# A change to a kernel

A Trainium2 kernel in raw Bass. Each change is traced through the code before it is run; then its result is given, and at the end why.

## The inputs

From the reference program:

~~~python
kernel_name = 'mk_adj_ffn_d4_adj_r2_8b2232'
~~~

The reference program's inputs, by name, type and shape:

~~~text
x: float32 [64, 128, 128]
adj: float32 [64, 128, 128]
L0_gnn_W_rel: float32 [128, 128]
L0_gnn_b_rel: float32 [128]
L0_gnn_W_root: float32 [128, 128]
L0_gnn_ln_gamma: float32 [128]
L0_gnn_ln_beta: float32 [128]
L0_ffn_U_i: float32 [128, 128]
L0_ffn_V_i: float32 [128, 128]
L0_ffn_b_i: float32 [128]
L0_ffn_U_f: float32 [128, 128]
L0_ffn_V_f: float32 [128, 128]
L0_ffn_b_f: float32 [128]
L0_ffn_U_c: float32 [128, 128]
L0_ffn_V_c: float32 [128, 128]
L0_ffn_b_c: float32 [128]
L0_ffn_U_o: float32 [128, 128]
L0_ffn_V_o: float32 [128, 128]
L0_ffn_b_o: float32 [128]
L1_gnn_weight: float32 [256, 128]
L1_gnn_bias: float32 [128]
L1_ffn_Wr: float32 [128, 8]
L1_ffn_br: float32 [8]
L1_ffn_W1: float32 [8, 128, 256]
L1_ffn_b1: float32 [8, 256]
L1_ffn_W2: float32 [8, 256, 128]
L1_ffn_b2: float32 [8, 128]
L1_ffn_gamma: float32 [128]
L1_ffn_beta: float32 [128]
L2_gnn_Wq: float32 [128, 128]
L2_gnn_Wk: float32 [128, 128]
L2_gnn_Wv: float32 [128, 128]
L2_gnn_Wo: float32 [128, 128]
L2_gnn_bo: float32 [128]
L2_ffn_Wr: float32 [128, 8]
L2_ffn_W1s: float32 [128, 512]
L2_ffn_b1s: float32 [512]
L2_ffn_W2s: float32 [512, 128]
L2_ffn_b2s: float32 [128]
L2_ffn_W1p: float32 [8, 128, 512]
L2_ffn_b1p: float32 [8, 512]
L2_ffn_W2p: float32 [8, 512, 128]
L2_ffn_b2p: float32 [8, 128]
L3_gnn_weight: float32 [128, 128]
L3_gnn_bias: float32 [128]
L3_ffn_router_w: float32 [32, 128]
L3_ffn_router_b: float32 [32]
L3_ffn_W1: float32 [32, 128, 32]
L3_ffn_b1: float32 [32, 32]
L3_ffn_W2: float32 [32, 32, 128]
L3_ffn_b2: float32 [32, 128]
~~~

## The kernel

This version passes the check below. Parts that the changes do not touch are left out, as marked.

~~~python
import concourse.bass as bass
from concourse import mybir
from contextlib import ExitStack
FP32 = mybir.dt.float32
INT32 = mybir.dt.int32
UINT32 = mybir.dt.uint32
ALU = mybir.AluOpType
ACT = mybir.ActivationFunctionType
AX = mybir.AxisListType
P = 128
B, T, H = 64, 128, 128
G = 4
NG = B // G
# ... lines 14 to 20 left out
HD = H // HEADS
HP = 32
HC = P // HP
NC = HEADS // HC
E2, F2 = 8, 512
C2 = F2 // P
# ... lines 27 to 47 left out
def in_turn(n, parts):
    depth = max(lag for lag, _ in parts)
    for j in range(n + depth):
        for lag, emit in parts:
            if 0 <= j - lag < n:
                emit(j - lag)
def unrolled(n, parts):
    in_turn(n, [(lag, lambda i, emit=emit: emit(i, i % 2, i // 2)) for lag, emit in parts])
def reused(eng, sem, i, lag, per=1):
    if isinstance(i, int) and i < lag:
        return
    eng.wait_ge(sem, (i - (lag - 1)) * per)
def program(nc, a, out):
    ctx = ExitStack()
    with ctx:
# ... lines 63 to 68 left out
        def lb(name, shape, dt=FP32):
            return layers[0].enter_context(nc.sbuf_tensor(name, shape, dt))
# ... lines 71 to 76 left out
        def sems(phase, names):
            release()
            held.extend(nc.alloc_semaphore(name=f"{phase}_{n}") for n in names.split())
            return type("Signals", (), dict(zip(names.split(), held)))
        X = sb("X", [P, B * H])
        AT = sb("AT", [P, B * T])
        FEAT = sb("FEAT", [P, B * T])
        AUX = sb("AUX", [P, B * T + B])
        EXP = sb("EXP", [P, 6144])
        BANKS = ctx.enter_context(nc.psum_tensor("BANKS", [P, 8, 512], FP32))
        PS = [BANKS[:, k, :] for k in range(8)]
        ident = sb("ident", [P, P])
        ones = sb("ones", [P, P])
# ... lines 90 to 94 left out
        MV = sb("MV", [P, 2, G, 2])
        RS = sb("RS", [P, 2, 5, G])
# ... lines 97 to 107 left out
        POS = sb("POS", [P, 2, B], INT32)
# ... lines 109 to 111 left out
        def tile(t, k):
            return t[:, k * T:(k + 1) * T]
# ... lines 114 to 133 left out
        def inverse_deviation(pool, i, par, mv, rs, s_mv, s_var, s_rstd):
            pool.wait_ge(s_mv, i + 1)
            pool.tensor_tensor(rs[:, par, 0, :], mv[:, par, :, 1], epsilon[:], ALU.add).then_inc(s_var, 1)
            pool.wait_ge(s_var, i + 1)
            pool.tensor_tensor(rs[:, par, 1, :], rs[:, par, 0, :], mhalf[:], ALU.pow).then_inc(s_rstd, 1)
# ... lines 139 to 161 left out
            def _(sp):
                weight("rel", [H, H], a["L0_gnn_W_rel"], sp, load0)
                weight("root", [H, H], a["L0_gnn_W_root"], sp, load0)
                weight("g0", [H, 1], column(a["L0_gnn_ln_gamma"]), sp, load0)
                weight("be0", [H, 1], column(a["L0_gnn_ln_beta"]), sp, load0)
                weight("b0", [H, 1], column(a["L0_gnn_b_rel"]), sp, load0)
# ... lines 168 to 177 left out
            def _(sp):
                def load(i, par, half):
                    reused(sp, s.adjT_ps, i, 2)
                    sin = (s.in0, s.in1)[par]
                    sp.dma_start(STAGE[:, par].rearrange("p (b j) -> p b j", b=G), dgroup(adj_v, i)).then_inc(sin, 16)
                    sp.dma_start(cols(X, i).rearrange("p (b j) -> p b j", b=G), dgroup(x_v, i)).then_inc(sin, 16)
                pipelined(sp, NG, [(0, load)])
# ... lines 185 to 253 left out
                def xT(i, par, half):
                    pe.wait_ge(s.xn2, i + 1)
                    reused(pe, s.xT, i, 1)
                    transpose4(pe, PS[5], WE[:, par], s.x_ps)
# ... lines 258 to 276 left out
                def xT(i, par, half):
                    act.wait_ge(s.x_ps, i + 1)
                    dst = FEAT_v[:, G * i:G * i + G, :] if isinstance(i, int) else FEAT_v[:, bass.ds(i * G, G), :]
                    act.copy(dst, PS[5].rearrange("p (b t) -> p b t", b=G)).then_inc(s.xT, 1)
# ... lines 281 to 298 left out
            def _(sp):
                for gate in "cio":
                    sp.dma_start(wr["U" + gate][:], a["L0_ffn_U_" + gate]).then_inc(s.w, 16)
                    sp.dma_start(wr["V" + gate][:], a["L0_ffn_V_" + gate]).then_inc(s.w, 16)
                    sp.dma_start(wr["b" + gate][:], column(a["L0_ffn_b_" + gate])).then_inc(s.w, 16)
            @block.gpsimd
            def _(pool):
                pool.memset(HS[:, 0:B], 0.0).then_inc(s.zero, 1)
                pool.memset(cell[:, 1, :], 0.0).then_inc(s.zero, 1)
# ... lines 308 to 379 left out
        with nc.Block() as block:
# ... lines 381 to 385 left out
                def load(i, par, half):
                    reused(sp, s.adjT_ps, i, 2)
                    sp.dma_start(STAGE[:, par].rearrange("p (b j) -> p b j", b=G),
                                 dgroup(adj_v, i)).then_inc((s.in0, s.in1)[par], 16)
                pipelined(sp, NG, [(0, load)])
            @block.gpsimd
            def _(pool):
# ... lines 393 to 396 left out
                def dev(i, par, half):
                    inverse_deviation(pool, i, par, MV, RS, s.mv, s.var, s.rstd)
# ... lines 399 to 444 left out
                def xT(i, par, half):
                    pe.wait_ge(s.xn, i + 1)
                    reused(pe, s.xT, i, 1)
                    transpose4(pe, PS[2], WA[:, par], s.x_ps)
# ... lines 449 to 479 left out
                def xT(i, par, half):
                    act.wait_ge(s.x_ps, i + 1)
                    reused(act, s.conv, i, 2)
                    act.copy(WB[:, par], PS[2]).then_inc(s.xT, 1)
# ... lines 484 to 533 left out
            def _(pool):
                pool.iota(PIDX1[:], [[0, 1]], base=0, channel_multiplier=1, allow_small_or_imprecise_dtypes=True
                          ).then_inc(s.pidx, 1)
# ... lines 537 to 554 left out
            def _(act):
                act.wait_ge(s.nm, 1)
                act.activation(R[:, 2, :], R[:, 0, :], ACT.Exp, bias=c1[:, 0:1], accum_out=c1[:, 1:2]).then_inc(s.e, 1)
                act.wait_ge(s.nm2, 1)
                act.activation(R[:, 8, :], R[:, 6, :], ACT.Exp, bias=c1[:, 2:3], accum_out=c1[:, 3:4]).then_inc(s.e2, 1)
                act.wait_ge(s.d, 1)
                act.activation(R[:, 11, 1:2], R[:, 11, 0:1], ACT.Exp).then_inc(s.ed, 1)
# ... lines 562 to 630 left out
        with nc.Block() as block:
            @block.sync
            def _(sp):
                def load(i):
                    reused(sp, s.h_ps, i, R_W1)
                    for k in range(2):
                        e = sp.value_load(EIDX[:, 2 * i + k:2 * i + k + 1]).with_bounds(min_val=0, max_val=E1 - 1)
                        sp.dma_start(W1S[:, i % R_W1, k, :], a["L1_ffn_W1"][bass.ds(e, 1)].rearrange("o d f -> (o d) f")
                                     ).then_inc(s_w[i % R_W1], 16)
                in_turn(B, [(0, load)])
            @block.gpsimd
            def _(pool):
# ... lines 643 to 650 left out
                def dev(i):
                    par = i % 2
                    pool.wait_ge(s.mv, i + 1)
                    pool.tensor_tensor(RSB[:, par, 0, 0:1], MVB[:, par, 0, 1:2], epsilon[:, 0:1], ALU.add).then_inc(s.var, 1)
                    pool.wait_ge(s.var, i + 1)
                    pool.tensor_tensor(RSB[:, par, 1, 0:1], RSB[:, par, 0, 0:1], mhalf[:, 0:1], ALU.pow).then_inc(s.rstd, 1)
# ... lines 657 to 659 left out
            def _(pe):
                def up(i):
# ... lines 662 to 668 left out
                def down(i):
# ... lines 670 to 683 left out
            def _(act):
                def gelu(i):
                    act.wait_ge(s.h_ps, i + 1)
                    reused(act, s.y_ps, i, 2)
                    for k in range(2):
                        for c in range(C1):
                            last = act.activation(tile(HB[:, i % 2], k * C1 + c), tile(PS[i % 2], k * C1 + c), ACT.Gelu,
                                                  bias=BT1[:, c, 2 * i + k:2 * i + k + 1])
# ... lines 692 to 729 left out
        with nc.Block() as block:
            @block.sync
            def _(sp):
# ... lines 733 to 738 left out
                for tile_at in range(HC):
                    for chunk in range(NC):
                        h = HC * (tile_at % 2) + 2 * chunk + tile_at // 2
                        at = HP * tile_at + HD * chunk
                        sp.dma_start(WoP[at:at + HD, :], a["L2_gnn_Wo_T"][h * HD:(h + 1) * HD, :]).then_inc(s.w, 16)
            @block.gpsimd
            def _(pool):
                pool.memset(WqP[:], 0.0).then_inc(s.zero, 1)
                pool.memset(WkP[:], 0.0).then_inc(s.zero, 1)
                def dev(i, par, half):
                    inverse_deviation(pool, i, par, MV, RS, s.mv, s.var, s.rstd)
# ... lines 750 to 770 left out
                def xT(i, par, half):
                    pe.wait_ge(s.xn, i + 1)
                    reused(pe, s.xT, i, 1)
                    transpose4(pe, PS[0], WA[:, par], s.x_ps)
# ... lines 775 to 784 left out
                def xT(i, par, half):
                    act.wait_ge(s.x_ps, i + 1)
                    reused(act, s.keep, i, 2)
                    reused(act, s.v_ps, i, 2)
                    act.copy(WB[:, par], PS[0]).then_inc(s.xT, 1)
# ... lines 790 to 797 left out
        VP = EXP[:, 4 * SW:4 * SW + 2 * HEADS * HP].rearrange("p (a h d) -> p a h d", a=2, h=HEADS)
# ... lines 799 to 804 left out
        NEGMAX = lb("NEGMAX", [P, 2, HEADS])
        with nc.Block() as block:
            @block.gpsimd
            def _(pool):
# ... lines 809 to 814 left out
                def vp(i, par, half):
                    reused(pool, s.pv, i, 2)
                    at = VP[:, par].rearrange("p (c k m) d -> p c k m d", c=2, k=2)
# ... lines 818 to 873 left out
            def _(act):
# ... lines 875 to 878 left out
                def exps(i, par, half):
                    reused(act, s.pT, i, 2, 2)
                    for k in range(2):
                        act.wait_ge(s.top, 2 * i + k + 1)
                        for n in range(4):
                            j, c = 2 * k + n // 2, n % 2
                            last = act.activation(tile(EXS[:, par], 4 * k + n), tile(PS[j], c), ACT.Exp,
                                                  bias=NEGMAX[:, par, 4 * k + n:4 * k + n + 1])
# ... lines 887 to 889 left out
            def _(v):
                def tops(i, par, half):
                    reused(v, s.ex, i, 2, 2)
                    for k in range(2):
                        v.wait_ge(s.score, 2 * i + k + 1)
                        v.tensor_reduce(NEGMAX[:, par, 4 * k:4 * k + 4].rearrange("p (j c) -> p j c", j=2),
                                        BANKS[:, 2 * k:2 * k + 2, 0:NC * T].rearrange("p j (c t) -> p j c t", c=NC),
                                        AX.X, ALU.max, negate=True).then_inc(s.top, 1)
                def weigh(i, par, half):
                    reused(v, s.pv, i, 2)
                    for k in range(2):
                        v.wait_ge(s.pT, 2 * i + k + 1)
                        adj = cols(AT, i, T).unsqueeze(1).to_broadcast([P, 4, T])
# ... lines 903 to 906 left out
                    v.wait_ge(s.pv, i + 1)
                    v.reciprocal(INV[:, par], DEN).then_inc(s.inv, 1)
                    v.wait_ge(s.inv, i + 1)
                    reused(v, s.y, i, 2)
                    v.tensor_tensor(OT[:, par], NUM, INV[:, par], ALU.mult).then_inc(s.ot, 1)
                def add(i, par, half):
                    v.wait_ge(s.y, i + 1)
# ... lines 914 to 921 stand in the diff
        IDX = lb("IDX", [P, 2, G, 8], UINT32)
        IDXG = lb("IDXG", [P, 2, G, 2])
        TH = lb("TH", [P, 2, 2, G])
        OH = lb("OH", [P, NG, G, 2, E2])
        PFA = lb("PFA", [P, NG, G, 2])
        MR = lb("MR", [P, 4, G, E2])
        MS = lb("MS", [P, E2])
        CAR = lb("CAR", [P, 4, E2])
        RB = lb("RB", [P, G, E2])
        PP = lb("PP", [P, G, 2, E2])
        EBASE = lb("EBASE", [P, G, E2])
        UPPER = lb("UPPER", [P, P])
        b1_2 = lb("b1_2", [P, C2])
        B1P = lb("B1P", [E2, F2])
        B2BC = lb("B2BC", [P, E2, H])
        B2SH = lb("B2SH", [P, H])
        ROW2 = H + 1
        R_SEND = 7
        s_sent = (s.sent0, s.sent1, s.sent2, s.sent3, s.sent4, s.sent5, s.sent6)
        OUTBOX = FEAT[:, 0:R_SEND * 2 * G * ROW2].rearrange("p (a n k w) -> p a n k w", a=R_SEND, n=2, k=G)
        OUTBOX_I = FEAT[:, 0:R_SEND * 2 * G * ROW2].bitcast(INT32).rearrange("p (a n k w) -> p a n k w", a=R_SEND, n=2, k=G)
        W1_2 = AUX[:, 0:E2 * F2].rearrange("p (e f) -> p e f", e=E2)
        IDS = lb("IDS", [P, 2, B], INT32)
        W2_2 = AUX[:, E2 * F2:2 * E2 * F2].rearrange("p (c d) -> p c d", d=H)
        W1_sh, W2_sh = WC[:, 0], WC[:, 1].rearrange("p (c d) -> p c d", d=H)
        XTS = [ring[:, k] for ring in (WA, WB, WD) for k in range(2)] + [EXP[:, 4096 + k * GW:4096 + (k + 1) * GW] for k in range(4)]
        R_XT = len(XTS)
        HSH = EXP[:, 0:2 * C2 * GW].rearrange("p (a n) -> p a n", a=2)
        CAP2 = B * T + P
        NONE2 = lb("NONE2", [P, H + 2 * E2])
        ROWS2 = E2 * CAP2 + E2 * P
        sent2 = nc.dram_tensor("scratch_sent2", (ROWS2, ROW2), FP32, kind="Internal").ap()
        NT2 = 2 * B * T // P + E2
# ... lines 955 to 961 stand in the diff
                sp.dma_start(W1_sh, a["L2_ffn_W1s"]).then_inc(load_sh, 16)
                sp.dma_start(W2_sh, a["L2_ffn_W2s"].rearrange("(c p) d -> p c d", p=P)).then_inc(load_sh, 16)
                sp.dma_start(b1_2[:], a["L2_ffn_b1s_T"]).then_inc(load_sh, 16)
                sp.dma_start(W1_2, a["L2_ffn_W1p"].rearrange("e d f -> d e f")).then_inc(load_e2, 16)
                sp.dma_start(W2_2, a["L2_ffn_W2p"].rearrange("e (c p) d -> p (e c) d", p=P)).then_inc(load_e2, 16)
                sp.dma_start(B1P[:], a["L2_ffn_b1p"]).then_inc(load_e2, 16)
                sp.dma_start(B2BC[:].rearrange("p e d -> p (e d)"),
                             a["L2_ffn_b2p"].rearrange("e d -> (e d)").partition_broadcast(P)).then_inc(load_e2, 16)
                sp.dma_start(B2SH[:], a["L2_ffn_b2s"].partition_broadcast(P)).then_inc(load_e2, 16)
                sp.wait_ge(s.ctab, 4)
# ... lines 972 to 1000 stand in the diff
                    pe.wait_ge(s.xn, i + 1)
                    reused(pe, s.xT, i, 1)
                    for k in range(G):
                        last = pe.transpose(tile(PS[0], k), OUTBOX[:, i % R_SEND, 0, k, 0:H], ident[:])
                    last.then_inc(s.x_ps, 1)
                def logits(i):
                    pe.wait_ge(s.xT, i + 1)
                    reused(pe, s.lg, i, 1)
                    for k in range(G):
                        last = pe.matmul(PS[1][:, k * E2:(k + 1) * E2], tile(XTS[i % R_XT], k), wr2[:], start=True, stop=True)
                    last.then_inc(s.lg_ps, 1)
                def up(i):
                    if i == 0:
                        pe.wait_ge(load_sh, 3 * 16)
                    for c in range(C2):
                        u = i * C2 + c
                        reused(pe, s.gelu, u, 2)
                        pe.matmul(PS[2 + c % 2], W1_sh[:, c * P:(c + 1) * P], XTS[i % R_XT], start=True, stop=True
                                  ).then_inc(s.h_ps, 1)
                def down(i):
# ... lines 1021 to 1027 left out
                def rank(i):
                    pe.wait_ge(s.m, i + 1)
                    if i:
                        pe.wait_ge(s.car, i)
                        pe.wait_ge(s.rb, i)
                    dst = PS[6][:, 0:G * E2]
                    pe.matmul(dst, UPPER[:], MR[:, i % 4].rearrange("p g e -> p (g e)"), start=True, stop=False, skip_group_check=True)
                    for k in range(G - 1):
                        rest = MR[:, i % 4, k, :].unsqueeze(1).to_broadcast([P, G - 1 - k, E2])
                        pe.matmul(PS[6][:, (k + 1) * E2:G * E2].rearrange("p (g e) -> p g e", e=E2), ones[:], rest,
                                  start=False, stop=False, skip_group_check=True)
                    before = CAR[:, i % 4, :].unsqueeze(1).to_broadcast([P, G, E2])
                    pe.matmul(dst.rearrange("p (g e) -> p g e", e=E2), ones[:], before,
                              start=False, stop=True, skip_group_check=True).then_inc(s.rk, 1)
# ... lines 1042 to 1047 stand in the diff
                    act.wait_ge(s.x_ps, i + 1)
                    reused(act, s.h_ps, i, R_XT, C2)
                    act.copy(XTS[i % R_XT], PS[0]).then_inc(s.xT, 1)
                def twin(i):
                    act.wait_ge(s.xn, i + 1)
                    act.copy(OUTBOX[:, i % R_SEND, 1, :, 0:H], OUTBOX[:, i % R_SEND, 0, :, 0:H]).then_inc(s.twin, 1)
                def gelu(i):
                    if i == 0:
                        act.wait_ge(load_sh, 3 * 16)
                    reused(act, s.y, i, 2)
                    for c in range(C2):
                        act.wait_ge(s.h_ps, i * C2 + c + 1)
                        act.activation(HSH[:, i % 2, c * GW:(c + 1) * GW], PS[2 + c % 2], ACT.Gelu,
                                       bias=b1_2[:, c:c + 1]).then_inc(s.gelu, 1)
                def th(i):
# ... lines 1063 to 1068 stand in the diff
                    statistics(v, i, i % 2, STATS, MV, s.raw, s.mv)
                def norm(i):
                    slot, par = i % R_SEND, i % 2
                    v.wait_ge(s.rstd, i + 1)
                    if i >= R_SEND:
                        v.wait_ge(s_sent[slot], 2 * G * 16 * (i // R_SEND))
                    v.tensor_copy(OUTBOX_I[:, slot, :, :, H], IDS[:, :, G * i:G * i + G]).then_inc(s.ids, 1)
                    for k in range(G):
                        last = v.tensor_scalar(OUTBOX[:, slot, 0, k, 0:H], cols(X, G * i + k, H), MV[:, par, k, 0:1],
                                               RS[:, par, 1, k:k + 1], ALU.subtract, ALU.mult)
                    last.then_inc(s.xn, 1)
                def top(i):
                    par = i % 2
                    v.wait_ge(s.lg_ps, i + 1)
                    v.tensor_copy(LG[:, par].rearrange("p g e -> p (g e)"), PS[1][:, 0:G * E2]).then_inc(s.lg, 1)
                    wait_apart(v, s.lg, i + 1)
                    for k in range(G):
                        last = v.max(TOP[:, par, k, :], LG[:, par, k, :])
                    last.then_inc(s.top, 1)
                    wait_apart(v, s.top, i + 1)
# ... lines 1089 to 1093 left out
                def choice(i):
# ... lines 1095 to 1101 left out
                    v.tensor_tensor(OH[:, i], iota8[:].unsqueeze(1).unsqueeze(1).to_broadcast([P, G, 2, E2]),
                                    IDXG[:, par].unsqueeze(3).to_broadcast([P, G, 2, E2]), ALU.is_equal).then_inc(s.oh, 1)
                    v.wait_ge(s.oh, i + 1)
# ... lines 1105 to 1107 left out
                    v.reduce_sum(MS[:], MR[:, ring].rearrange("p g e -> p e g"), AX.X).then_inc(s.ms, 1)
                    v.wait_ge(s.ms, i + 1)
                    v.tensor_tensor(CAR[:, (i + 1) % 4, :], CAR[:, ring, :], MS[:], ALU.add).then_inc(s.car, 1)
                def place(i):
                    v.wait_ge(s.rk, i + 1)
                    v.tensor_tensor(RB[:].rearrange("p g e -> p (g e)"), PS[6][:, 0:G * E2],
                                    EBASE[:].rearrange("p g e -> p (g e)"), ALU.add).then_inc(s.rb, 1)
                    v.wait_ge(s.rb, i + 1)
                    v.tensor_tensor(PP[:], OH[:, i], RB[:].unsqueeze(2).to_broadcast([P, G, 2, E2]), ALU.mult).then_inc(s.pp, 1)
                    v.wait_ge(s.pp, i + 1)
                    v.reduce_sum(PFA[:, i], PP[:], AX.X).then_inc(s.pf, 1)
                    v.wait_ge(s.pf, i + 1)
                    v.tensor_copy(POS[:, :, G * i:G * i + G].rearrange("p n g -> p g n"), PFA[:, i]).then_inc(s.pos, 1)
                def add(i):
                    v.wait_ge(s.y, i + 1)
# ... lines 1123 to 1286 stand in the diff
                       "lg_ps lg top idx idf hot ms car rk rb pp pf pos neg posw dw dws g1 ctab got0 got1 got2 half used blank "
                       "sent0 sent1 sent2 sent3 sent4 sent5 sent6")
        s_got = (s.got0, s.got1, s.got2)
        GOT = EXP[:, 0:3 * 2 * GW].rearrange("p (a n k) -> p a n k", a=3, n=2)
        dw = lb("dw", [H, H])
        dwn = lb("dwn", [H, H])
        w3 = lb("w3", [H, H])
        b3row = lb("b3row", [1, H])
# ... lines 1295 to 1317 left out
        sent3 = nc.dram_tensor("scratch_sent3", (ROWS3, ROW3), FP32, kind="Internal").ap()
# ... lines 1319 to 1324 left out
        with nc.Block() as block:
# ... lines 1326 to 1350 left out
            def _(pool):
# ... lines 1352 to 1357 left out
                pool.affine_select(out=UPPER3[:], in_=ones[:], compare_op=ALU.is_gt, fill=0.0, base=0,
                                   pattern=[[1, P]], channel_multiplier=-1).then_inc(s.ctab, 1)
# ... lines 1360 to 1362 left out
                def dev(i):
                    inverse_deviation(pool, i, i % 2, MV, RS, s.mv, s.var, s.rstd)
                def dev2(i):
                    inverse_deviation(pool, i, i % 2, MVB, RSB, s.mv2, s.var2, s.rstd2)
                def send(i):
# ... lines 1368 to 1378 left out
                def xT(i):
                    pe.wait_ge(s.xn, i + 1)
                    reused(pe, s.xT, i, 1)
                    transpose4(pe, PS[0], WA[:, i % 2], s.x_ps)
# ... lines 1383 to 1430 left out
                def xT(i):
                    act.wait_ge(s.x_ps, i + 1)
                    reused(act, s.sw_ps, i, 2)
                    act.copy(WB[:, i % 2], PS[0]).then_inc(s.xT, 1)
# ... lines 1435 to 1453 left out
            def _(v):
# ... lines 1455 to 1484 left out
                def top(i):
# ... lines 1486 to 1566 left out
        with nc.Block() as block:
            @block.gpsimd
            def _(pool):
# ... lines 1570 to 1573 left out
                pool.affine_select(out=TRI3, in_=TRI3, compare_op=ALU.is_ge, fill=0.0, base=0,
                                   pattern=[[1, E3], [-1, E3]], channel_multiplier=0).then_inc(s.tri, 1)
                def send(t):
                    pool.wait_ge(s.y, t // 4 + 1)
                    pool.indirect_dma_start(out=out_rows, out_offset=bass.IndirectOffsetOnAxis(ap=XI3_I[:, t % R3, H + 2:ROW3], axis=0),
                                            in_=YO3[:, t % R3, :], in_offset=None, bounds_check=B * T - 1, oob_is_err=False).then_inc(s_out3[t // 4 % RG3], 16)
# ... lines 1580 to 1583 left out
            def _(sp):
                def load(t):
                    r = sp.value_load(ROWI3[0:1, t:t + 1]).with_bounds(min_val=0, max_val=ROWS3 - P)
                    if t >= R3:
                        sp.wait_ge(s_out3[t // 4 % RG3], 4 * 16 * (t // R3))
                    sp.dma_start(XI3[:, t % R3, :], sent3[bass.ds(r, P), :]).then_inc(s_in3[t % R3], 16)
# ... lines 1590 to 1598 left out
                def bias(t):
# ... lines 1600 to 1606 left out
            def _(pe):
# ... lines 1608 to 1619 left out
                def turn(t):
                    pe.wait_ge(s.xn, t + 1)
                    reused(pe, s.xT, t, 2)
                    pe.transpose(PS[t % 2][:, 0:P], XN3[:, t % 4, :], ident[:]).then_inc(s.t_ps, 1)
                def keep_warm(t):
                    pe.matmul(PS[5][:, 0:P], ident[:], W1_3[:, 0:P], start=True, stop=True)
                def up(t):
# ... lines 1627 to 1639 left out
                def down(t):
# ... lines 1641 to 1675 left out
            def _(v):
# ... lines 1677 to 1717 left out
                def xT(t):
                    v.wait_ge(s.t_ps, t + 1)
                    reused(v, s.h_ps, t, 4)
                    v.tensor_copy(XT3[:, t % 4, :], PS[t % 2][:, 0:P]).then_inc(s.xT, 1)
                def raw(t):
# ... lines 1723 to 1727 left out
                def result(t):
                    q = t // 4
                    if t % 4 == 3:
# ... lines 1731 to 1733 left out
                        at = (4 * q) % R3
# ... lines 1735 to 1761 left out
~~~

## The check

Each version is built for the chip and then run in the instruction-level simulator with its race detector on. The run must end, and the outputs must be finite and agree with the reference within bounds. A version can fail by a data race, a semaphore race, a deadlock, NaN or inf, wrong values, a read of memory that it has not written, or a refusal by the build. The simulator fills memory that was never written with NaN and refuses most reads of bytes that still belong to an earlier tile.

## Change 1, to the kernel above

~~~diff
--- before.py
+++ after.py
@@ -914,8 +914,12 @@
                     v.tensor_tensor(cols(X, i, H), cols(X, i, H), OUT, ALU.add).then_inc(s.x1, 1)
                 unrolled(B, [(2, tops), (3, weigh), (5, add), (4, divide)])
         layer()
-        s = sems("rt2", "w blank ctab raw mv var rstd xn x_ps xT lg_ps lg top idx idf d th w2 oh m ms car rk rb pp pf pos ids twin sent "
-                        "sent0 sent1 sent2 sent3 sent4 sent5 sent6 h_ps gelu y add")
+        s = sems("rt2", "w blank ctab raw mv var rstd xn x_ps xT lg_ps lg top idx idf d th w2 oh m ms car rk rb pp pf pos ids "
+                 "twin sent sent0 sent1 sent2 sent3 sent4 sent5 sent6 h_ps gelu y add "
+                 "ex2_tot ex2_sh ex2_zr ex2_blank ex2_b0 ex2_ai ex2_bi ex2_nt ex2_tri ex2_cu ex2_ge ex2_sel ex2_prp "
+                 "ex2_prv ex2_dd ex2_row ex2_ex ex2_oneh ex2_bb ex2_bt ex2_b2 ex2_tab ex2_in0 ex2_in1 ex2_in2 ex2_in3 "
+                 "ex2_in4 ex2_in5 ex2_t_ps ex2_xT ex2_h_ps ex2_gelu ex2_y_ps ex2_y ex2_out0 ex2_out1 ex2_out2 ex2_out3 "
+                 "ex2_out4 ex2_out5 ex2_out6 ex2_out7 ex2_w1 ex2_in6 ex2_in7 ")
         wr2 = lb("wr2", [H, E2])
         LG = lb("LG", [P, 2, G, E2])
         TOP = lb("TOP", [P, 2, G, 8])
@@ -955,7 +959,69 @@
         made2 = nc.dram_tensor("scratch_made2", (2 * B * T + 2 * E2 * P, H), FP32, kind="Internal").ap()
         load_sh = ctx.enter_context(nc.semaphore("load_sh"))
         load_e2 = ctx.enter_context(nc.semaphore("load_e2"))
+        R_IN, R_OUT, R_H, R_W = 8, 8, 3, 4
+        s_in = (s.ex2_in0, s.ex2_in1, s.ex2_in2, s.ex2_in3, s.ex2_in4, s.ex2_in5, s.ex2_in6, s.ex2_in7)
+        s_out = (s.ex2_out0, s.ex2_out1, s.ex2_out2, s.ex2_out3, s.ex2_out4, s.ex2_out5, s.ex2_out6, s.ex2_out7)
+        room = lambda at, n: EXP[:, at:at + n]
+        XI = FEAT[:, 0:R_IN * ROW2].rearrange("p (a n) -> p a n", a=R_IN)
+        XI_I = FEAT[:, 0:R_IN * ROW2].bitcast(INT32).rearrange("p (a n) -> p a n", a=R_IN)
+        XTI = FEAT[:, 1100:1100 + 3 * P].rearrange("p (a n) -> p a n", a=3)
+        YO = FEAT[:, 1500:1500 + R_OUT * H].rearrange("p (a n) -> p a n", a=R_OUT)
+        HR = FEAT[:, 4096:4096 + R_H * F2].rearrange("p (a n) -> p a n", a=R_H)
+        W1R = FEAT[:, 6144:6144 + R_W * F2].rearrange("p (a n) -> p a n", a=R_W)
+        GE = room(0, NT2 * E2).rearrange("p (t e) -> p t e", e=E2)
+        PRP = room(1200, NT2 * E2).rearrange("p (t e) -> p t e", e=E2)
+        TT = lb("TT", [P, NT2])[:]
+        PREV, TOE, DD, ROWF, ONEH = (room(2600 + 200 * k, NT2) for k in range(5))
+        BT = room(4096, C2 * NT2).rearrange("p (c t) -> p c t", c=C2)
+        ZROW = lb("ZROW", [P, E2], INT32)
+        AI = lb("AI", [P, E2], INT32)
+        BI = lb("BI", [P, E2], INT32)
+        NTF = lb("NTF", [P, E2])
+        TRI = lb("TRI", [P, E2, E2])
+        CUP = lb("CUP", [P, E2, E2])
+        CUM = lb("CUM", [P, E2])
+        PIDX = lb("PIDX", [P, 1])
+        EOF = lb("EOF", [P, NT2])
+        EOFI = lb("EOFI", [P, NT2], INT32)
+        ROWI = lb("ROWI", [P, NT2], INT32)
         with nc.Block() as block:
+            @block.gpsimd
+            def _(pool):
+                pool.iota(TT, [[1, NT2]], base=0, channel_multiplier=0, allow_small_or_imprecise_dtypes=True)
+                pool.iota(PIDX[:], [[0, 1]], base=0, channel_multiplier=1, allow_small_or_imprecise_dtypes=True)
+                pool.memset(TRI[:], 1.0).then_inc(s.ex2_b0, 1)
+                pool.wait_ge(s.ex2_b0, 1)
+                pool.affine_select(out=TRI[:], in_=TRI[:], compare_op=ALU.is_ge, fill=0.0, base=0,
+                                   pattern=[[1, E2], [-1, E2]], channel_multiplier=0).then_inc(s.ex2_tri, 1)
+                pool.iota(EBASE[:], [[0, G], [CAP2, E2]], base=0, channel_multiplier=0, allow_small_or_imprecise_dtypes=True)
+                pool.memset(NONE2[:], 0.0).then_inc(s.blank, 1)
+                pool.memset(CAR[:, 0, :], 0.0).then_inc(s.ctab, 1)
+                pool.iota(IDS[:], [[B * T, 2], [T, B]], base=0, channel_multiplier=1).then_inc(s.ctab, 1)
+                pool.wait_ge(s.blank, 1)
+                pool.iota(NONE2[:, H:H + 2 * E2].bitcast(INT32), [[P, 2 * E2]], base=2 * B * T, channel_multiplier=1).then_inc(s.ctab, 1)
+                pool.affine_select(out=UPPER[:], in_=ones[:], compare_op=ALU.is_gt, fill=0.0, base=0,
+                                   pattern=[[1, P]], channel_multiplier=-1).then_inc(s.ctab, 1)
+                def dev(i):
+                    inverse_deviation(pool, i, i % 2, MV, RS, s.mv, s.var, s.rstd)
+                def send(i):
+                    pool.wait_ge(s.pos, i + 1)
+                    pool.wait_ge(s.twin, i + 1)
+                    for k in range(G):
+                        b = G * i + k
+                        for n in range(2):
+                            pool.indirect_dma_start(out=sent2, out_offset=bass.IndirectOffsetOnAxis(ap=POS[:, n, b:b + 1], axis=0),
+                                                    in_=OUTBOX[:, i % R_SEND, n, k, :], in_offset=None).then_inc(s_sent[i % R_SEND], 16)
+                in_turn(NG, [(0, dev), (6, send)])
+                for r in range(R_SEND):
+                    pool.wait_ge(s_sent[r], 2 * G * 16 * len(range(r, NG, R_SEND)))
+                def send(t):
+                    pool.wait_ge(s.ex2_y, t + 1)
+                    pool.indirect_dma_start(out=made2, out_offset=bass.IndirectOffsetOnAxis(ap=XI_I[:, t % R_IN, H:ROW2], axis=0),
+                                            in_=YO[:, t % R_OUT, :], in_offset=None).then_inc(s_out[t % R_OUT], 16)
+                in_turn(NT2, [(0, send)])
+                for k in range(R_OUT):
+                    pool.wait_ge(s_out[k], 16 * (NT2 // R_OUT))
             @block.sync
             def _(sp):
                 sp.dma_start(wr2[:], a["L2_ffn_Wr"]).then_inc(s.w, 16)
@@ -972,29 +1038,20 @@
                 for k in range(E2):
                     sp.dma_start(sent2[E2 * CAP2 + k * P:E2 * CAP2 + (k + 1) * P, :], NONE2[:, E2 + k:E2 + k + ROW2]).then_inc(s.blank, 16)
                 sp.wait_ge(s.blank, 1 + E2 * 16)
-            @block.gpsimd
-            def _(pool):
-                pool.iota(EBASE[:], [[0, G], [CAP2, E2]], base=0, channel_multiplier=0, allow_small_or_imprecise_dtypes=True)
-                pool.memset(NONE2[:], 0.0).then_inc(s.blank, 1)
-                pool.memset(CAR[:, 0, :], 0.0).then_inc(s.ctab, 1)
-                pool.iota(IDS[:], [[B * T, 2], [T, B]], base=0, channel_multiplier=1).then_inc(s.ctab, 1)
-                pool.wait_ge(s.blank, 1)
-                pool.iota(NONE2[:, H:H + 2 * E2].bitcast(INT32), [[P, 2 * E2]], base=2 * B * T, channel_multiplier=1).then_inc(s.ctab, 1)
-                pool.affine_select(out=UPPER[:], in_=ones[:], compare_op=ALU.is_gt, fill=0.0, base=0,
-                                   pattern=[[1, P]], channel_multiplier=-1).then_inc(s.ctab, 1)
-                def dev(i):
-                    inverse_deviation(pool, i, i % 2, MV, RS, s.mv, s.var, s.rstd)
-                def send(i):
-                    pool.wait_ge(s.pos, i + 1)
-                    pool.wait_ge(s.twin, i + 1)
-                    for k in range(G):
-                        b = G * i + k
-                        for n in range(2):
-                            pool.indirect_dma_start(out=sent2, out_offset=bass.IndirectOffsetOnAxis(ap=POS[:, n, b:b + 1], axis=0),
-                                                    in_=OUTBOX[:, i % R_SEND, n, k, :], in_offset=None).then_inc(s_sent[i % R_SEND], 16)
-                in_turn(NG, [(0, dev), (6, send)])
+                def load(t):
+                    r = sp.value_load(ROWI[0:1, t:t + 1]).with_bounds(min_val=0, max_val=ROWS2 - P)
+                    if t >= R_IN:
+                        sp.wait_ge(s_out[t % R_OUT], 16 * (t // R_OUT))
+                    sp.dma_start(XI[:, t % R_IN, :], sent2[bass.ds(r, P), :]).then_inc(s_in[t % R_IN], 16)
+                sp.wait_ge(s.ex2_zr, 1)
+                for e in range(E2):
+                    r = sp.value_load(ZROW[0:1, e:e + 1]).with_bounds(min_val=0, max_val=ROWS2 - P)
+                    sp.dma_start(sent2[bass.ds(r, P), :], NONE2[:, e:e + ROW2]).then_inc(s.ex2_blank, 16)
+                sp.wait_ge(s.ex2_tab, 1)
                 for r in range(R_SEND):
-                    pool.wait_ge(s_sent[r], 2 * G * 16 * len(range(r, NG, R_SEND)))
+                    sp.wait_ge(s_sent[r], 2 * G * 16 * len(range(r, NG, R_SEND)))
+                sp.wait_ge(s.ex2_blank, E2 * 16)
+                in_turn(NT2, [(0, load)])
             @block.tensor
             def _(pe):
                 def xT(i):
@@ -1042,6 +1099,37 @@
                 pe.wait_ge(s.w, 16)
                 pe.wait_ge(s.ctab, 4)
                 in_turn(NG, [(1, xT), (2, logits), (5, rank), (8, up), (9, down)])
+                pe.wait_ge(load_e2, 5 * 16)
+                pe.matmul(PS[7][:, 0:E2], ones[:], CAR[:, NG % 4, :], start=True, stop=True).then_inc(s.ex2_tot, 1)
+                pe.wait_ge(s.ex2_oneh, 1)
+                for c in range(C2):
+                    last = pe.matmul(PS[6 + c // 2][:, (c % 2) * 256:(c % 2) * 256 + NT2], B1P[:, c * P:(c + 1) * P], ONEH[0:E2, :],
+                                     start=True, stop=True)
+                last.then_inc(s.ex2_bb, 1)
+                def turn(t):
+                    pe.wait_ge(s_in[t % R_IN], 16 * (t // R_IN + 1))
+                    reused(pe, s.ex2_xT, t, 2)
+                    pe.transpose(PS[t % 2][:, 0:P], XI[:, t % R_IN, 0:H], ident[:]).then_inc(s.ex2_t_ps, 1)
+                def up(t):
+                    pe.wait_ge(s.ex2_xT, t + 1)
+                    pe.wait_ge(s.ex2_w1, t + 1)
+                    reused(pe, s.ex2_gelu, t, 2)
+                    for c in range(C2):
+                        last = pe.matmul(tile(PS[2 + t % 2], c), W1R[:, t % R_W, c * P:(c + 1) * P],
+                                         XTI[:, t % 3, :], start=True, stop=True)
+                    last.then_inc(s.ex2_h_ps, 1)
+                def down(t):
+                    e = pe.value_load(EOFI[0:1, t:t + 1]).with_bounds(min_val=0, max_val=E2 - 1)
+                    pe.wait_ge(s.ex2_gelu, t + 1)
+                    reused(pe, s.ex2_y, t, 2)
+                    for c in range(C2):
+                        last = pe.matmul(PS[4 + t % 2][:, 0:H], tile(HR[:, t % R_H], c),
+                                         W2_2.rearrange("p c d -> p (c d)")[:, bass.ds(e * F2 + c * H, H)],
+                                         start=(c == 0), stop=(c == C2 - 1))
+                    last.then_inc(s.ex2_y_ps, 1)
+                pe.wait_ge(load_e2, 5 * 16)
+                pe.wait_ge(s.ex2_tab, 1)
+                in_turn(NT2, [(0, turn), (1, up), (2, down)])
             @block.scalar
             def _(act):
                 def xT(i):
@@ -1063,6 +1151,19 @@
                     act.wait_ge(s.d, i + 1)
                     act.activation(TH[:, i % 2, 1, :], TH[:, i % 2, 0, :], ACT.Tanh, scale=0.5).then_inc(s.th, 1)
                 in_turn(NG, [(1, xT), (2, twin), (3, th), (8, gelu)])
+                def gelu(t):
+                    act.wait_ge(s.ex2_h_ps, t + 1)
+                    reused(act, s.ex2_y_ps, t, R_H)
+                    for c in range(C2):
+                        last = act.activation(tile(HR[:, t % R_H], c), tile(PS[2 + t % 2], c), ACT.Gelu,
+                                              bias=BT[:, c, t:t + 1])
+                    last.then_inc(s.ex2_gelu, 1)
+                def xT(t):
+                    act.wait_ge(s.ex2_t_ps, t + 1)
+                    reused(act, s.ex2_h_ps, t, 3)
+                    act.copy(XTI[:, t % 3, :], PS[t % 2][:, 0:P]).then_inc(s.ex2_xT, 1)
+                act.wait_ge(s.ex2_bt, 1)
+                in_turn(NT2, [(0, xT), (1, gelu)])
             @block.vector
             def _(v):
                 def stats(i):
@@ -1123,164 +1224,59 @@
                     v.tensor_tensor(cols(X, i), cols(X, i), PS[4 + i % 2], ALU.add).then_inc(s.add, 1)
                 v.wait_ge(s.ctab, 4)
                 in_turn(NG, [(1, norm), (0, stats), (3, top), (6, place), (4, choice), (10, add)])
-        s = sems("ex2", "tot sh zr blank b0 ai bi nt tri cu ge sel prp prv dd row ex oneh bb bt b2 tab in0 in1 in2 in3 in4 in5 t_ps xT h_ps "
-                        "gelu y_ps y out0 out1 out2 out3 out4 out5 out6 out7 w1 in6 in7")
-        R_IN, R_OUT, R_H, R_W = 8, 8, 3, 4
-        s_in = (s.in0, s.in1, s.in2, s.in3, s.in4, s.in5, s.in6, s.in7)
-        s_out = (s.out0, s.out1, s.out2, s.out3, s.out4, s.out5, s.out6, s.out7)
-        room = lambda at, n: EXP[:, at:at + n]
-        XI = FEAT[:, 0:R_IN * ROW2].rearrange("p (a n) -> p a n", a=R_IN)
-        XI_I = FEAT[:, 0:R_IN * ROW2].bitcast(INT32).rearrange("p (a n) -> p a n", a=R_IN)
-        XTI = FEAT[:, 1100:1100 + 3 * P].rearrange("p (a n) -> p a n", a=3)
-        YO = FEAT[:, 1500:1500 + R_OUT * H].rearrange("p (a n) -> p a n", a=R_OUT)
-        HR = FEAT[:, 4096:4096 + R_H * F2].rearrange("p (a n) -> p a n", a=R_H)
-        W1R = FEAT[:, 6144:6144 + R_W * F2].rearrange("p (a n) -> p a n", a=R_W)
-        GE = room(0, NT2 * E2).rearrange("p (t e) -> p t e", e=E2)
-        PRP = room(1200, NT2 * E2).rearrange("p (t e) -> p t e", e=E2)
-        TT = room(2400, NT2)
-        PREV, TOE, DD, ROWF, ONEH = (room(2600 + 200 * k, NT2) for k in range(5))
-        BT = room(4096, C2 * NT2).rearrange("p (c t) -> p c t", c=C2)
-        ZROW = lb("ZROW", [P, E2], INT32)
-        AI = lb("AI", [P, E2], INT32)
-        BI = lb("BI", [P, E2], INT32)
-        NTF = lb("NTF", [P, E2])
-        TRI = lb("TRI", [P, E2, E2])
-        CUP = lb("CUP", [P, E2, E2])
-        CUM = lb("CUM", [P, E2])
-        PIDX = lb("PIDX", [P, 1])
-        EOF = lb("EOF", [P, NT2])
-        EOFI = lb("EOFI", [P, NT2], INT32)
-        ROWI = lb("ROWI", [P, NT2], INT32)
-        with nc.Block() as block:
-            @block.gpsimd
-            def _(pool):
-                pool.iota(TT, [[1, NT2]], base=0, channel_multiplier=0, allow_small_or_imprecise_dtypes=True)
-                pool.iota(PIDX[:], [[0, 1]], base=0, channel_multiplier=1, allow_small_or_imprecise_dtypes=True)
-                pool.memset(TRI[:], 1.0).then_inc(s.b0, 1)
-                pool.wait_ge(s.b0, 1)
-                pool.affine_select(out=TRI[:], in_=TRI[:], compare_op=ALU.is_ge, fill=0.0, base=0,
-                                   pattern=[[1, E2], [-1, E2]], channel_multiplier=0).then_inc(s.tri, 1)
-                def send(t):
-                    pool.wait_ge(s.y, t + 1)
-                    pool.indirect_dma_start(out=made2, out_offset=bass.IndirectOffsetOnAxis(ap=XI_I[:, t % R_IN, H:ROW2], axis=0),
-                                            in_=YO[:, t % R_OUT, :], in_offset=None).then_inc(s_out[t % R_OUT], 16)
-                in_turn(NT2, [(0, send)])
-                for k in range(R_OUT):
-                    pool.wait_ge(s_out[k], 16 * (NT2 // R_OUT))
-            @block.sync
-            def _(sp):
-                def load(t):
-                    r = sp.value_load(ROWI[0:1, t:t + 1]).with_bounds(min_val=0, max_val=ROWS2 - P)
-                    if t >= R_IN:
-                        sp.wait_ge(s_out[t % R_OUT], 16 * (t // R_OUT))
-                    sp.dma_start(XI[:, t % R_IN, :], sent2[bass.ds(r, P), :]).then_inc(s_in[t % R_IN], 16)
-                sp.wait_ge(s.zr, 1)
-                for e in range(E2):
-                    r = sp.value_load(ZROW[0:1, e:e + 1]).with_bounds(min_val=0, max_val=ROWS2 - P)
-                    sp.dma_start(sent2[bass.ds(r, P), :], NONE2[:, e:e + ROW2]).then_inc(s.blank, 16)
-                sp.wait_ge(s.tab, 1)
-                sp.wait_ge(s.blank, E2 * 16)
-                in_turn(NT2, [(0, load)])
-            @block.tensor
-            def _(pe):
-                pe.matmul(PS[7][:, 0:E2], ones[:], CAR[:, NG % 4, :], start=True, stop=True).then_inc(s.tot, 1)
-                pe.wait_ge(s.oneh, 1)
-                for c in range(C2):
-                    last = pe.matmul(PS[6 + c // 2][:, (c % 2) * 256:(c % 2) * 256 + NT2], B1P[:, c * P:(c + 1) * P], ONEH[0:E2, :],
-                                     start=True, stop=True)
-                last.then_inc(s.bb, 1)
-                def turn(t):
-                    pe.wait_ge(s_in[t % R_IN], 16 * (t // R_IN + 1))
-                    reused(pe, s.xT, t, 2)
-                    pe.transpose(PS[t % 2][:, 0:P], XI[:, t % R_IN, 0:H], ident[:]).then_inc(s.t_ps, 1)
-                def up(t):
-                    pe.wait_ge(s.xT, t + 1)
-                    pe.wait_ge(s.w1, t + 1)
-                    reused(pe, s.gelu, t, 2)
-                    for c in range(C2):
-                        last = pe.matmul(tile(PS[2 + t % 2], c), W1R[:, t % R_W, c * P:(c + 1) * P],
-                                         XTI[:, t % 3, :], start=True, stop=True)
-                    last.then_inc(s.h_ps, 1)
-                def down(t):
-                    e = pe.value_load(EOFI[0:1, t:t + 1]).with_bounds(min_val=0, max_val=E2 - 1)
-                    pe.wait_ge(s.gelu, t + 1)
-                    reused(pe, s.y, t, 2)
-                    for c in range(C2):
-                        last = pe.matmul(PS[4 + t % 2][:, 0:H], tile(HR[:, t % R_H], c),
-                                         W2_2.rearrange("p c d -> p (c d)")[:, bass.ds(e * F2 + c * H, H)],
-                                         start=(c == 0), stop=(c == C2 - 1))
-                    last.then_inc(s.y_ps, 1)
-                pe.wait_ge(load_e2, 5 * 16)
-                pe.wait_ge(s.tab, 1)
-                in_turn(NT2, [(0, turn), (1, up), (2, down)])
-            @block.scalar
-            def _(act):
-                def gelu(t):
-                    act.wait_ge(s.h_ps, t + 1)
-                    reused(act, s.y_ps, t, R_H)
-                    for c in range(C2):
-                        last = act.activation(tile(HR[:, t % R_H], c), tile(PS[2 + t % 2], c), ACT.Gelu,
-                                              bias=BT[:, c, t:t + 1])
-                    last.then_inc(s.gelu, 1)
-                def xT(t):
-                    act.wait_ge(s.t_ps, t + 1)
-                    reused(act, s.h_ps, t, 3)
-                    act.copy(XTI[:, t % 3, :], PS[t % 2][:, 0:P]).then_inc(s.xT, 1)
-                act.wait_ge(s.bt, 1)
-                in_turn(NT2, [(0, xT), (1, gelu)])
-            @block.vector
-            def _(v):
-                v.wait_ge(s.tot, 1)
-                v.tensor_tensor(ZROW[:], PS[7][:, 0:E2], EBASE[:, 0, :], ALU.add).then_inc(s.zr, 1)
-                v.tensor_scalar(AI[:], PS[7][:, 0:E2], float(P - 1), None, ALU.add).then_inc(s.ai, 1)
-                v.wait_ge(s.ai, 1)
-                v.tensor_scalar(BI[:], AI[:], 7, None, ALU.arith_shift_right).then_inc(s.bi, 1)
-                v.wait_ge(s.bi, 1)
-                v.tensor_copy(NTF[:], BI[:]).then_inc(s.nt, 1)
-                v.wait_ge(s.nt, 1)
-                v.wait_ge(s.tri, 1)
-                v.tensor_tensor(CUP[:], TRI[:], NTF[:].unsqueeze(1).to_broadcast([P, E2, E2]), ALU.mult).then_inc(s.cu, 1)
-                v.wait_ge(s.cu, 1)
-                v.reduce_sum(CUM[:], CUP[:], AX.X).then_inc(s.cu, 1)
-                v.wait_ge(s.cu, 2)
+                v.wait_ge(s.ex2_tot, 1)
+                v.tensor_tensor(ZROW[:], PS[7][:, 0:E2], EBASE[:, 0, :], ALU.add).then_inc(s.ex2_zr, 1)
+                v.tensor_scalar(AI[:], PS[7][:, 0:E2], float(P - 1), None, ALU.add).then_inc(s.ex2_ai, 1)
+                v.wait_ge(s.ex2_ai, 1)
+                v.tensor_scalar(BI[:], AI[:], 7, None, ALU.arith_shift_right).then_inc(s.ex2_bi, 1)
+                v.wait_ge(s.ex2_bi, 1)
+                v.tensor_copy(NTF[:], BI[:]).then_inc(s.ex2_nt, 1)
+                v.wait_ge(s.ex2_nt, 1)
+                v.wait_ge(s.ex2_tri, 1)
+                v.tensor_tensor(CUP[:], TRI[:], NTF[:].unsqueeze(1).to_broadcast([P, E2, E2]), ALU.mult).then_inc(s.ex2_cu, 1)
+                v.wait_ge(s.ex2_cu, 1)
+                v.reduce_sum(CUM[:], CUP[:], AX.X).then_inc(s.ex2_cu, 1)
+                v.wait_ge(s.ex2_cu, 2)
                 v.tensor_tensor(GE, TT.unsqueeze(2).to_broadcast([P, NT2, E2]), CUM[:].unsqueeze(1).to_broadcast([P, NT2, E2]),
-                                ALU.is_ge).then_inc(s.ge, 1)
-                v.wait_ge(s.ge, 1)
-                v.reduce_sum(TOE, GE, AX.X).then_inc(s.sel, 1)
-                v.tensor_tensor(PRP, GE, NTF[:].unsqueeze(1).to_broadcast([P, NT2, E2]), ALU.mult).then_inc(s.prp, 1)
-                v.wait_ge(s.prp, 1)
-                v.reduce_sum(PREV, PRP, AX.X).then_inc(s.prv, 1)
-                v.wait_ge(s.sel, 1)
-                v.tensor_scalar(EOF[:], TOE, float(E2 - 1), None, ALU.min).then_inc(s.ex, 1)
-                v.wait_ge(s.prv, 1)
-                v.tensor_tensor(DD, TT, PREV, ALU.subtract).then_inc(s.dd, 1)
-                v.wait_ge(s.ex, 1)
-                v.tensor_scalar(ONEH, EOF[:], PIDX[:, 0:1], None, ALU.is_equal).then_inc(s.oneh, 1)
-                v.tensor_copy(EOFI[:], EOF[:]).then_inc(s.ex, 1)
-                v.wait_ge(s.dd, 1)
-                v.tensor_scalar(DD, DD, float(P), None, ALU.mult).then_inc(s.dd, 1)
-                v.wait_ge(s.dd, 2)
-                v.scalar_tensor_tensor(ROWF, TOE, float(CAP2), DD, ALU.mult, ALU.add).then_inc(s.row, 1)
-                v.wait_ge(s.ex, 2)
-                v.wait_ge(s.row, 1)
-                v.tensor_copy(ROWI[:], ROWF).then_inc(s.tab, 1)
+                                ALU.is_ge).then_inc(s.ex2_ge, 1)
+                v.wait_ge(s.ex2_ge, 1)
+                v.reduce_sum(TOE, GE, AX.X).then_inc(s.ex2_sel, 1)
+                v.tensor_tensor(PRP, GE, NTF[:].unsqueeze(1).to_broadcast([P, NT2, E2]), ALU.mult).then_inc(s.ex2_prp, 1)
+                v.wait_ge(s.ex2_prp, 1)
+                v.reduce_sum(PREV, PRP, AX.X).then_inc(s.ex2_prv, 1)
+                v.wait_ge(s.ex2_sel, 1)
+                v.tensor_scalar(EOF[:], TOE, float(E2 - 1), None, ALU.min).then_inc(s.ex2_ex, 1)
+                v.wait_ge(s.ex2_prv, 1)
+                v.tensor_tensor(DD, TT, PREV, ALU.subtract).then_inc(s.ex2_dd, 1)
+                v.wait_ge(s.ex2_ex, 1)
+                v.tensor_scalar(ONEH, EOF[:], PIDX[:, 0:1], None, ALU.is_equal).then_inc(s.ex2_oneh, 1)
+                v.tensor_copy(EOFI[:], EOF[:]).then_inc(s.ex2_ex, 1)
+                v.wait_ge(s.ex2_dd, 1)
+                v.tensor_scalar(DD, DD, float(P), None, ALU.mult).then_inc(s.ex2_dd, 1)
+                v.wait_ge(s.ex2_dd, 2)
+                v.scalar_tensor_tensor(ROWF, TOE, float(CAP2), DD, ALU.mult, ALU.add).then_inc(s.ex2_row, 1)
+                v.wait_ge(s.ex2_ex, 2)
+                v.wait_ge(s.ex2_row, 1)
+                v.tensor_copy(ROWI[:], ROWF).then_inc(s.ex2_tab, 1)
                 v.wait_ge(load_e2, 5 * 16)
-                v.tensor_tensor(B2BC[:], B2BC[:], B2SH[:].unsqueeze(1).to_broadcast([P, E2, H]), ALU.add).then_inc(s.b2, 1)
-                v.wait_ge(s.bb, 1)
+                v.tensor_tensor(B2BC[:], B2BC[:], B2SH[:].unsqueeze(1).to_broadcast([P, E2, H]), ALU.add).then_inc(s.ex2_b2, 1)
+                v.wait_ge(s.ex2_bb, 1)
                 v.tensor_copy(BT[:, 0:2, :], PS[6].rearrange("p (c t) -> p c t", c=2)[:, :, 0:NT2])
-                v.tensor_copy(BT[:, 2:4, :], PS[7].rearrange("p (c t) -> p c t", c=2)[:, :, 0:NT2]).then_inc(s.bt, 1)
+                v.tensor_copy(BT[:, 2:4, :], PS[7].rearrange("p (c t) -> p c t", c=2)[:, :, 0:NT2]).then_inc(s.ex2_bt, 1)
                 def first(t):
                     e = v.value_load(EOFI[0:1, t:t + 1]).with_bounds(min_val=0, max_val=E2 - 1)
-                    reused(v, s.h_ps, t, R_W)
-                    v.tensor_copy(W1R[:, t % R_W, :], W1_2[:, bass.ds(e, 1), :].rearrange("p a f -> p (a f)")).then_inc(s.w1, 1)
+                    reused(v, s.ex2_h_ps, t, R_W)
+                    v.tensor_copy(W1R[:, t % R_W, :], W1_2[:, bass.ds(e, 1), :].rearrange("p a f -> p (a f)")).then_inc(s.ex2_w1, 1)
                 def result(t):
                     e = v.value_load(EOFI[0:1, t:t + 1]).with_bounds(min_val=0, max_val=E2 - 1)
-                    v.wait_ge(s.y_ps, t + 1)
+                    v.wait_ge(s.ex2_y_ps, t + 1)
                     if t >= R_OUT:
                         v.wait_ge(s_out[t % R_OUT], 16 * (t // R_OUT))
                     v.tensor_tensor(YO[:, t % R_OUT, :], PS[4 + t % 2][:, 0:H],
-                                    B2BC[:].rearrange("p e d -> p (e d)")[:, bass.ds(e * H, H)], ALU.add).then_inc(s.y, 1)
-                v.wait_ge(s.b2, 1)
+                                    B2BC[:].rearrange("p e d -> p (e d)")[:, bass.ds(e * H, H)], ALU.add).then_inc(s.ex2_y, 1)
+                v.wait_ge(s.ex2_b2, 1)
+                for r in range(R_SEND):
+                    v.wait_ge(s_sent[r], 2 * G * 16 * len(range(r, NG, R_SEND)))
                 in_turn(NT2, [(0, first), (3, result)])
         layer()
         s = sems("l3", "w raw mv var rstd xn x_ps xT sw_ps sw conv x1 raw2 mv2 var2 rstd2 nb xn2 ids twin f_ps f "
~~~

### Trace

1. The diff, in order.
- Hunk 1: the 45 `ex2` semaphores join the `rt2` set, renamed `ex2_...`.
- Hunk 2: the `ex2` views and tensors are declared before the first block. `TT` moves from `room(2400, NT2)` to its own `lb("TT", [P, NT2])`. Pool's body moves to the front, with TT/PIDX/TRI set up first and the second `send` last.
- Hunk 3: sp gains the `ZROW` blanks, `ex2_tab`, the `s_sent` waits, `ex2_blank` and the loads.
- Hunk 4: PE gains a `load_e2` wait, the total matmul (PS[7]), the bias matmuls (PS[6], PS[7]), and turn/up/down.
- Hunk 5: ScalarE gains its second phase.
- Hunk 6: VectorE gains its second phase plus `s_sent` waits. The second `nc.Block()` and its separation of engines disappear.

2. Sizes. NT2 = 2*64*128/128 + 8 = 136, ROW2 = 129, NG = 16. OUTBOX covers FEAT columns 0 to 7*2*4*129 = 7224. XI covers 0:1032, XTI 1100:1484, YO 1500:2524, HR 4096:5632, W1R 6144:8192. All of them overlap OUTBOX. HSH covers EXP 0:4096 (GW = 512) and four XTS slots cover 4096:6144. These overlap GE 0:1088, PRP 1200:2288, PREV to ONEH 2600:3536 and BT 4096:4640.

3. Do the early Pool writes hit live data? TT at EXP 2400 would have lain in HSH, but `TT = lb("TT", [P, NT2])[:]` removes that. PIDX and TRI are `lb` tensors. VectorE reads TT and PIDX after `v.wait_ge(s.ex2_tri, 1)`, whose increment follows both iotas on Pool. Each operand is read lane by lane, and `ex2_b0` separates the TRI memset from its `affine_select`. EBASE is read after `ctab` 4, incremented after its iota. These close.

4. Semaphores. The `rt2` names number 41 and the `ex2` names 45, so 86 in one set against 256 on the core. The prefixes keep `blank`, `xT`, `h_ps`, `gelu` and `y` apart. Every wait in the second phase carries the prefix or is `s_sent`, `s_in`, `s_out` or `load_e2`. In hunk 4, `reused(pe, s.ex2_xT, t, 2)` and its fellows start from zero as before.

5. Total matmul: `pe.matmul(PS[7][:, 0:E2], ones[:], CAR[:, NG % 4, :], ...)` reads CAR slot 0. Its last writer is choice(15), which raises `s.car` to 16. rank(15) waits only for `s.car` 15, and the old boundary supplied the rest. Is 16 ordered now? VectorE runs choice(15) at turn 19 and add(i) at turn i+10, so add(13) at turn 23. PE's down(15) writes PS[4 + 15 % 2] = PS[5], which add(13) reads. The body of `down` is left out, but add(13)'s read must be ordered before that overwrite, and the only later VectorE signal that fits is `s.add` (14 after add(13)). add(13) follows choice(15) in VectorE's queue, which the Trainium skill's PSUM page describes as strict FIFO. The kernel also signals groups of VectorE instructions by their last one. Given that ordering, the CAR write precedes PE's read. This is the tightest point, and part of it rests on an unseen line.

6. EXP overlays. VectorE writes GE only after `v.wait_ge(s.ex2_tot, 1)`. The total matmul stands after every up and down on PE, and matmuls complete in program order. All PE reads of HSH and XTS are therefore finished. ScalarE's writes to HSH fed down(15) through `s.gelu`, and its XTS writes fed up. BT at 4096 is written later still, after `ex2_bb`. Nothing remains open in EXP.

7. FEAT overlays, sp first. load(0) writes XI slot 0 after `ex2_tab`, then after each `s_sent[r]` reaches 128 * len(range(r, 16, 7)): 384 for r = 0 and 1, 256 for the others. That is every OUTBOX read by an indirect DMA. `ex2_tab` follows VectorE's whole first phase and, via `ex2_tot`, PE's transposes. ScalarE's twin(15) precedes send(15) by `pool.wait_ge(s.twin, i + 1)`.
XTI and HR follow s_in → `ex2_t_ps` → ScalarE, so they inherit this. W1R is written by first(0), which does not depend on sp, but VectorE has its own loop of `s_sent` waits just before `in_turn(NT2, ...)`. YO lies in the same queue behind it. FEAT is covered on all three paths.

8. DRAM `sent2`. The blank DMAs now start after `ex2_zr`, before the `s_sent` waits, so send(15) can be in flight. Do rows meet? `ZROW` = count_e + e*CAP2, while POS = EBASE + rank with rank from 0 to count_e - 1. Blanks take count_e to count_e + 127, inside CAP2 = 8192 + 128 since a token picks an expert at most once. The rows are disjoint. Would a footprint over all of `sent2` be charged? The earlier code already ran the tail-blank writes (`E2 * CAP2 + k * P`) on sp beside Pool's indirect sends with no wait between, and it passed. Actual rows therefore seem to count. Loads come after `s_sent`, `ex2_blank` 128 and `s.blank` 129, so load(0) and load(135) see finished rows.

9. PSUM. The total goes to PS[7], while add(15) may still read PS[5], a different bank. Bias matmuls write PS[6] and PS[7] after `ex2_oneh`, which follows VectorE's reads for ZROW and AI and place(15)'s read of PS[6]. turn(0) and turn(1) write PS[0] and PS[1] after `ex2_tab`. ScalarE's copy of PS[0] led to logits(15), and VectorE's LG copy is earlier in its queue. PS[2] and PS[3] were released by the last gelu, on which down(15) depends. down(0) and down(1) write PS[4] and PS[5] after add(14) and add(15), again through `ex2_tab`. No pair is open on the printed lines.

10. Weights. B1P is read at the bias matmuls, which the new `pe.wait_ge(load_e2, 5 * 16)` now guards. VectorE waits the same 80 before B2BC and W1_2. W2_2 has the second PE wait. sp issues all five before any `ex2` wait.

11. Cycles? PE finishes down(15), gives `ex2_tot`. VectorE needs `s.y` 16 from down(15), then `ex2_tot`. PE waits `ex2_oneh`, VectorE supplies it before waiting `ex2_bb`. ScalarE waits `ex2_bt`. Pool finishes all `send(i)` on `pos` and `twin` before waiting `ex2_y`, so `s_sent` always fills. load(8) waits s_out[0] ≥ 16, given by send(0), which needs result(0) at VectorE turn 3, needing first(0) to first(3). first(4) waits `ex2_h_ps` 1, from up(0). These complete. The final Pool waits are 16 * 17 = 272 each, matching 136/8. The redefined `send`, `gelu` and `xT` come after the earlier `in_turn` has emitted its instructions.

12. Space. Only TT is new: 136 * 4 = 544 bytes per partition. The full sum cannot be formed from the printed lines, and the growth is small.

13. Weighing. No certain fault appears. The riskiest new access is PE's read of `CAR[:, NG % 4, :]`, closed by the PS[5] reuse that down(15) must respect and by choice(15) preceding add(13). Next comes the blank write beside live sends, closed by disjoint rows. If the first closure failed, a data race on CAR would be met. The forecast is a pass.

Verdict before the run: it passes the check (chance of passing: 80 in 100).

### Result

The version passed the check.

## Why change 1 passed

A near version failed with a data race:

~~~text
RaceCondition: Single-core race (core 0)
READ(B1P) without proper synchronization with prior op WRITE(B1P) that updates load_e2 to 48, but this READ only waited on load_e2 >= 0. The prior op is SDMA packets on HWDGE queue of SP (qSPDynamicHW) engines 0,1,2,3,4,5,6,7 (#217 on engine 0).
Prior Instruction I-18751 :  SP DMACopy out=[dt.float32@B1P_set:[[512, 8], [1, 512]]] in=[dt.float32@in_L2_ffn_b1p_set:[[512, 8], [1, 512]]] queue=qSPDynamicHW mode=Copy oob_is_err=True cce_op=AluOpType.bypass single_packet=False ant_dge_precooked=True  update:S[load_e2]+=16
[cut]
~~~

From that version to this one:

~~~diff
--- before.py
+++ after.py
@@ -1100,4 +1100,5 @@
                 pe.wait_ge(s.ctab, 4)
                 in_turn(NG, [(1, xT), (2, logits), (5, rank), (8, up), (9, down)])
+                pe.wait_ge(load_e2, 5 * 16)
                 pe.matmul(PS[7][:, 0:E2], ones[:], CAR[:, NG % 4, :], start=True, stop=True).then_inc(s.ex2_tot, 1)
                 pe.wait_ge(s.ex2_oneh, 1)
~~~

The removed block boundary left `B1P` most exposed. sp loads it by DMA as the third of five transfers on `load_e2`. The bias matmul reads `B1P[:, c * P:(c + 1) * P]` on PE, now in the same block.

`pe.wait_ge(s.ex2_oneh, 1)` does not cover that load. VectorE raises `ex2_oneh` before its own `v.wait_ge(load_e2, 5 * 16)`. The other PE wait on `load_e2` stands after the bias matmuls.

This version adds `pe.wait_ge(load_e2, 5 * 16)` before the total matmul, so all five loads, 80 counts, have landed. The near version differs only by lacking that line. Its message names READ(B1P) against the WRITE that takes `load_e2` to 48, the third load, with the read having waited on `load_e2 >= 0`.

That the read had not waited for the load's count comes from the message. The Trainium skill's DMA page agrees: data is known to have landed only at the full increment. With five DMAs on one semaphore, only the full 80 is such a count. In the kernel before the change, the matmul stood in a second `nc.Block()`. That boundary likely ordered it.

The SBUF regions that the second phase reuses are guarded by printed waits: FEAT by the `s_sent` waits on sp and VectorE, and EXP by `ex2_tot`. `TT` has left EXP for a tensor of its own.

On a chip. No chip run of this version is shown, and a pass in the simulator leaves that open.

The trace in hindsight. The forecast was right. Step 10 decided it: it ties `B1P` to the new PE wait, although step 13 ranks `CAR` and the blank writes as riskier and leaves `B1P` out. 

Step 5 rests on the left-out body of `down` and on a guess that its PS[5] reuse waits for `s.add`. The pass shows that the checker found `CAR` ordered, but not by which line. Step 8 guessed that actual rows of `sent2` are compared. The pass fits that, and its disjoint rows follow from the printed numbers, with at most 8192 + 127 = 8319 below 8320. Step 12 could not form the space sum; the build accepted the added 544 bytes.

To carry over. When two blocks are merged into one, list for each engine the first read of every DMA-loaded tensor that the boundary used to precede, and check that this engine waits for the load's full count before that read, or on a signal raised after such a wait.
